# A change to a kernel

A Trainium2 kernel in raw Bass. Each change is traced through the code before it is run; then its result is given, and at the end why.

## The inputs

From the reference program:

~~~python
kernel_name = 'mk_cond_resid_d2_seqx_r4_b7c9f4'
_drawn_inputs = setup_inputs
def setup_inputs(seed: int=0):
    np.random.seed(seed)
    _w = jnp.asarray
    def _rec_inputs():
        import jax
        import jax.numpy as jnp
        _rk = jax.random.key(seed)
        x = -0.000125 + 0.9999 * jax.random.normal(jax.random.fold_in(_rk, 1), (32, 256, 256), jnp.float32)
        _lenS = 256 - jax.random.randint(jax.random.fold_in(_rk, 7), (32,), 0, max(1, 256 // 4) + 1, jnp.int32)
        _lenS2 = 256 - jax.random.randint(jax.random.fold_in(_rk, 8), (32,), 0, max(1, 256 // 4) + 1, jnp.int32)
        cond_1024 = 0.00782532 + 1.00527 * jax.random.normal(jax.random.fold_in(_rk, 11), (32, 256), jnp.float32)
        return (x, cond_1024)
    x, cond_1024 = _rec_inputs()
    def _L0_cond_setup():
        import jax, jax.numpy as jnp
        import numpy as np
        INV_SQRT2 = 0.7071067811865476
        key = jax.random.key(seed)
        k1, k2, k3, k4 = jax.random.split(key, 4)
        B, N, d = (8, 1024, 256)
        scale = 1.0 / np.sqrt(d)
        return {'v': jax.random.normal(k1, (B, N, d), dtype=jnp.float32), 'q_pool': jax.random.normal(k2, (B, d), dtype=jnp.float32), 'W1': jax.random.normal(k3, (d, d), dtype=jnp.float32) * scale, 'b1': jnp.zeros((d,), dtype=jnp.float32), 'W2': jax.random.normal(k4, (d, d), dtype=jnp.float32) * scale, 'b2': jnp.zeros((d,), dtype=jnp.float32)}
    _L0_cond_all = _L0_cond_setup()
    _L0_cond_in = {k: v for k, v in _L0_cond_all.items() if k in ('W1', 'b1', 'W2', 'b2')}
    del _L0_cond_all
    def _L1_cond_setup():
        import jax, jax.numpy as jnp
        import numpy as np
        N, T, D, H = (64, 128, 256, 256)
        key = jax.random.key(seed)
        k1, k2, k3, k4 = jax.random.split(key, 4)
        x = jax.random.normal(k1, (N, T, D), dtype=jnp.float32)
        h0 = jax.random.normal(k2, (N, H), dtype=jnp.float32)
        Wx = jax.random.normal(k3, (D, H), dtype=jnp.float32) / np.sqrt(D)
        Wh = jax.random.normal(k4, (H, H), dtype=jnp.float32) / np.sqrt(H)
        b = jnp.zeros((H,), dtype=jnp.float32)
        return {'x': x, 'h0': h0, 'Wx': Wx, 'Wh': Wh, 'b': b}
    _L1_cond_all = _L1_cond_setup()
    _L1_cond_in = {k: v for k, v in _L1_cond_all.items() if k in ('Wx', 'Wh', 'b')}
    del _L1_cond_all
    return {'x': x, 'cond_1024': cond_1024, 'L0_cond_W1': _L0_cond_in['W1'], 'L0_cond_b1': _L0_cond_in['b1'], 'L0_cond_W2': _L0_cond_in['W2'], 'L0_cond_b2': _L0_cond_in['b2'], 'L1_cond_Wx': _L1_cond_in['Wx'], 'L1_cond_Wh': _L1_cond_in['Wh'], 'L1_cond_b': _L1_cond_in['b']}
def setup_inputs(seed=0):
    import zlib
    import numpy as np
    out = dict(_drawn_inputs(seed))
    spreads = {'L0_cond_b1': (0.0, 0.8), 'L0_cond_b2': (0.0, 0.8), 'L1_cond_b': (0.0, 0.475)}
    factors = {}
    for name, (base, spread) in spreads.items():
        noise = np.random.default_rng([zlib.crc32(name.encode()), seed]).standard_normal(out[name].shape)
        drawn = base * np.exp(spread * noise) if base else spread * noise
        out[name] = jnp.asarray(drawn.astype(out[name].dtype))
    for name, factor in factors.items():
        out[name] = (out[name] * factor).astype(out[name].dtype)
    return out
~~~

## The kernel

This version passes the check below.

~~~python
from contextlib import ExitStack
import concourse.bass as bass
from concourse import mybir
F32 = mybir.dt.float32
BF16 = mybir.dt.bfloat16
ALU = mybir.AluOpType
ACT = mybir.ActivationFunctionType
P = 128
DMA = 16
def build(nc, x, w1_cond, w2, wx, wh, out):
    CHUNKS, HALVES, N = x.shape[1:]
    D = HALVES * P
    B = w1_cond.shape[2] - D - 3
    CS = N // B
    T = CHUNKS * CS
    assert (B, D, T, CS) == (32, 256, 256, 16)
    TURN, PART = 8, 4
    TURNS = T // TURN
    with ExitStack() as ctx:
        def sb(name, shape, dt=F32):
            return ctx.enter_context(nc.sbuf_tensor(name, shape, dt))
        def sem(name):
            return ctx.enter_context(nc.semaphore(name))
        w1_t = sb("w1_t", [P, HALVES, D + B + 3])
        cond_t = w1_t[:, :, D:D + B]
        w2_t = sb("w2_t", [P, HALVES, D])
        wx_sb = sb("wx_sb", [P, HALVES, D])
        wh_sb = sb("wh_sb", [P, HALVES, D])
        half_b = sb("half_b", [P, HALVES, 2])
        ones = sb("ones", [P, P], BF16)
        table_t = sb("table_t", [P, 1])
        z = sb("z", [P, HALVES, B])
        tanh_z = sb("tanh_z", [P, HALVES, B])
        tanh_z2 = sb("tanh_z2", [P, HALVES, B])
        silu2 = sb("silu2", [P, HALVES, B])
        g_t = sb("g_t", [P, HALVES, B])
        x1 = sb("x1", [P, CHUNKS, HALVES, N])
        x_ring = sb("x_ring", [P, HALVES, TURN * B])
        h_ring = sb("h_ring", [P, HALVES, TURN * B])
        bank = [[[ctx.enter_context(nc.psum_tensor(f"bank_{q}{e}{m}", [P, 512], F32)) for m in range(HALVES)]
                 for e in range(2)] for q in range(2)]
        z_ps = [[bank[1][layer][m][:, 256:256 + B] for m in range(HALVES)] for layer in range(2)]
        def z_of(s, m):
            cols = s % PART // 2 * B
            return bank[s // PART][s % 2][m][:, cols:cols + B]
        w1_loaded = [sem(f"w1_loaded_{k}") for k in range(HALVES)]
        w2_loaded = sem("w2_loaded")
        wx_loaded = sem("wx_loaded")
        wh_loaded = sem("wh_loaded")
        x_first_loaded = sem("x_first_loaded")
        x_loaded = [sem(f"x_loaded_{c}") for c in range(CHUNKS)]
        ones_ready = sem("ones_ready")
        half_b_ready = sem("half_b_ready")
        z1_product = sem("z1_product")
        z2_product = sem("z2_product")
        z_ready = sem("z_ready")
        tanh_z1_ready = sem("tanh_z1_ready")
        tanh_z2_ready = sem("tanh_z2_ready")
        silu_ready = sem("silu_ready")
        g_ready = sem("g_ready")
        first_input_ready = sem("first_input_ready")
        input_ready = [sem(f"input_ready_{q}") for q in range(2)]
        z_whole = [sem(f"z_whole_{m}") for m in range(HALVES)]
        h_ready = [[sem(f"h_ready_{s}{m}") for m in range(HALVES)] for s in range(TURN)]
        x1_ready = sem("x1_ready")
        out_ready = sem("out_ready")
        out_stored = sem("out_stored")
        STORES = [(c, 0, CS, (c + 1) * CS // 2) for c in range(CHUNKS - 1)]
        STORES += [(CHUNKS - 1, 0, 8, T // 2 - 4), (CHUNKS - 1, 8, 4, T // 2 - 2), (CHUNKS - 1, 12, 2, T // 2 - 1),
                   (CHUNKS - 1, 14, 1, T // 2), (CHUNKS - 1, 15, 1, T // 2 + 1)]
        FIRST = TURN * B
        block = ctx.enter_context(nc.Block())
        @block.sync
        def _(sp):
            sp.dma_start(w1_t[:, 0, :], w1_cond[:, 0, :]).then_inc(w1_loaded[0], DMA)
            sp.dma_start(w2_t[:], w2).then_inc(w2_loaded, DMA)
            sp.dma_start(x1[:, 0, :, 0:FIRST], x[:, 0, :, 0:FIRST]).then_inc(x_first_loaded, DMA)
            sp.dma_start(wx_sb[:], wx).then_inc(wx_loaded, DMA)
            sp.dma_start(wh_sb[:], wh).then_inc(wh_loaded, DMA)
            sp.dma_start(x1[:, 0, :, FIRST:N], x[:, 0, :, FIRST:N]).then_inc(x_loaded[0], DMA)
            sp.wait_ge(h_ready[5][1], 1)
            for c in range(1, CHUNKS):
                sp.dma_start(x1[:, c, :, :], x[:, c, :, :]).then_inc(x_loaded[c], DMA)
            for c, first, steps, count in STORES:
                sp.wait_ge(out_ready, count)
                cols = slice(first * B, (first + steps) * B)
                sp.dma_start(out[:, c, :, cols], x1[:, c, :, cols]).then_inc(out_stored, DMA)
            sp.wait_ge(out_stored, DMA * len(STORES))
        @block.scalar
        def _(act):
            act.dma_start(w1_t[:, 1, :], w1_cond[:, 1, :]).then_inc(w1_loaded[1], DMA)
            act.wait_ge(ones_ready, 1)
            nc.scalar.activation(table_t[:], ones[:, 0:1], ACT.Tanh)
            act.wait_ge(half_b_ready, 1)
            for m in range(HALVES):
                act.wait_ge(z1_product, m + 1)
                nc.scalar.activation(tanh_z[:, m, :], z_ps[0][m], ACT.Tanh, bias=half_b[:, m, 0:1],
                                     scale=0.5).then_inc(tanh_z1_ready, 1)
                nc.scalar.activation(z[:, m, :], z_ps[0][m], ACT.Identity, bias=w1_t[:, m, D + B:D + B + 1])\
                    .then_inc(z_ready, 1)
            for m in range(HALVES):
                act.wait_ge(z2_product, m + 1)
                nc.scalar.activation(tanh_z2[:, m, :], z_ps[1][m], ACT.Tanh, bias=half_b[:, m, 1:2],
                                     scale=0.25).then_inc(tanh_z2_ready, 1)
            for t in range(T):
                s = t % TURN
                for m in range(HALVES):
                    act.wait_ge(z_whole[m], t + 1)
                    nc.scalar.activation(h_ring[:, m, s * B:(s + 1) * B], z_of(s, m), ACT.Tanh,
                                         bias=w1_t[:, m, D + B + 2:D + B + 3]).then_inc(h_ready[s][m], 1)
        @block.tensor
        def _(pe):
            def by_columns(out, weights, moving, start=False, stop=False):
                for q in range(0, P, 32):
                    done = nc.tensor.matmul(out[q:q + 32], weights[:, q:q + 32], moving,
                                            start=start, stop=stop, skip_group_check=True)
                return done
            def warm_up(n, into):
                for _ in range(n):
                    by_columns(into[:, 256:256 + P], ones[:], ones[:], start=True, stop=True)
            def gate_product(layer, k, m, w_t, operand):
                return by_columns(z_ps[layer][m], w_t[:, k, m * P:(m + 1) * P], operand[:, k, :],
                                  start=(k == 0), stop=(k == HALVES - 1))
            def lay_input(part, e, k, m, opens):
                moving = x_ring[:, k, part * PART * B:(part + 1) * PART * B]\
                    .rearrange("p (s e b) -> p s e b", e=2, b=B)[:, :, e, :]
                into = bank[part][e][m][:, 0:2 * B].rearrange("p (s b) -> p s b", b=B)
                return by_columns(into, wx_sb[:, k, m * P:(m + 1) * P], moving, start=opens)
            def recur(s, k, m, h, start=False):
                return by_columns(z_of(s, m), wh_sb[:, k, m * P:(m + 1) * P], h, start=start, stop=(k == HALVES - 1))
            pe.wait_ge(ones_ready, 1)
            warm_up(22, bank[0][1][0])
            for m in range(HALVES):
                for k in range(HALVES):
                    if m == 0:
                        pe.wait_ge(w1_loaded[k], DMA)
                    done = gate_product(0, k, m, w1_t, cond_t)
                done.then_inc(z1_product, 1)
            warm_up(6, bank[0][1][0])
            pe.wait_ge(w2_loaded, DMA)
            for k in range(HALVES):
                pe.wait_ge(silu_ready, k + 1)
                for m in range(HALVES):
                    done = gate_product(1, k, m, w2_t, silu2)
                    if k == HALVES - 1:
                        done.then_inc(z2_product, 1)
                warm_up(3, bank[0][1][0])
            pe.wait_ge(wh_loaded, DMA)
            for m in range(HALVES):
                for k in range(HALVES):
                    recur(0, k, m, cond_t[:, k, :], start=(k == 0))
            pe.wait_ge(wx_loaded, DMA)
            for m in range(HALVES):
                for k in range(HALVES):
                    if m == 0:
                        pe.wait_ge(first_input_ready, k + 1)
                    done = lay_input(0, 0, k, m, opens=False)
                done.then_inc(z_whole[m], 1)
            pe.wait_ge(first_input_ready, 3)
            for k in range(HALVES):
                for m in range(HALVES):
                    lay_input(0, 1, k, m, opens=(k == 0))
            with nc.Fori(1, TURNS + 1, engines=bass.OrderedEngineSet([pe.engine]), head_slot={pe.engine: 0}) as turn:
                for s in range(TURN):
                    part = 1 - s // PART
                    if s % PART == 0:
                        pe.wait_ge(input_ready[part], turn)
                    for m in range(HALVES):
                        lay_input(part, s % PART // 2, s % 2, m, opens=(s % 2 == 0))
                    for k in range(HALVES):
                        pe.wait_ge(h_ready[s][k], turn)
                        for m in range(HALVES):
                            done = recur((s + 1) % TURN, k, m, h_ring[:, k, s * B:(s + 1) * B])
                            if k == HALVES - 1:
                                done.then_inc(z_whole[m], 1)
        @block.vector
        def _(dve):
            def steps_of(turn, part):
                first = (turn * TURN + part * PART) % CS * B
                return turn * TURN // CS, slice(first, first + PART * B)
            def scale(turn, part, in_place):
                c, cols = steps_of(turn, part)
                raw = x1[:, c, :, cols].rearrange("p k (s b) -> p k s b", b=B)
                ring = x_ring[:, :, part * PART * B:(part + 1) * PART * B].rearrange("p k (s b) -> p k s b", b=B)
                return nc.vector.tensor_tensor(raw if in_place else ring, raw,
                                               g_t[:].unsqueeze(2).to_broadcast([P, HALVES, PART, B]), ALU.mult)
            def scale_first(e, k):
                raw, ring = (a[:, k, 0:PART * B].rearrange("p k (s e b) -> p k s e b", e=2, b=B)[:, :, :, e, :]
                             for a in (x1[:, 0], x_ring))
                halves = raw.shape[1]
                nc.vector.tensor_tensor(ring, raw, g_t[:, k, :].unsqueeze(2).to_broadcast([P, halves, 2, B]), ALU.mult)\
                    .then_inc(first_input_ready, 1)
            def add_out(t, steps=2):
                c, cols = t // CS, slice(t % CS * B, (t % CS + steps) * B)
                s = t % TURN
                nc.vector.tensor_tensor(x1[:, c, :, cols], x1[:, c, :, cols], h_ring[:, :, s * B:(s + steps) * B],
                                        ALU.add).then_inc(out_ready, 1)
            nc.vector.memset(ones[:], 1.0).then_inc(ones_ready, 1)
            for k in range(HALVES):
                dve.wait_ge(w1_loaded[k], DMA)
            nc.vector.tensor_scalar(half_b[:], w1_t[:, :, D + B:D + B + 2], 0.5, None, ALU.mult)\
                .then_inc(half_b_ready, 1)
            for m in range(HALVES):
                dve.wait_ge(z_ready, m + 1)
                dve.wait_ge(tanh_z1_ready, m + 1)
                nc.vector.scalar_tensor_tensor(out=silu2[:, m, :], in0=tanh_z[:, m, :], scalar=1.0, in1=z[:, m, :],
                                               op0=ALU.add, op1=ALU.mult).then_inc(silu_ready, 1)
            dve.wait_ge(x_first_loaded, DMA)
            for m in range(HALVES):
                dve.wait_ge(tanh_z2_ready, m + 1)
                nc.vector.tensor_scalar(g_t[:, m, :], tanh_z2[:, m, :], 0.5, 2.5, ALU.mult, ALU.add)\
                    .then_inc(g_ready, 1)
                dve.wait_ge(g_ready, m + 1)
                scale_first(0, slice(m, m + 1))
            scale_first(1, slice(0, HALVES))
            scale(0, 1, in_place=False).then_inc(input_ready[1], 1)
            dve.wait_ge(first_input_ready, 3)
            scale(0, 0, in_place=True).then_inc(x1_ready, 1)
            dve.wait_ge(input_ready[1], 1)
            scale(0, 1, in_place=True).then_inc(x1_ready, 1)
            for turn in range(TURNS):
                for pair in range(TURN // 2):
                    t = turn * TURN + 2 * pair
                    if turn == 0 and pair % 2 == 0:
                        dve.wait_ge(x1_ready, pair // 2 + 1)
                    if t == T - 2:
                        dve.wait_ge(h_ready[TURN - 2][1], TURNS)
                        add_out(t, steps=1)
                        dve.wait_ge(h_ready[TURN - 1][0], TURNS)
                        dve.wait_ge(h_ready[TURN - 1][1], TURNS)
                        add_out(t + 1, steps=1)
                        break
                    dve.wait_ge(h_ready[2 * pair + 1][1], turn + 1)
                    add_out(t)
                    part = pair // 2
                    if turn + 1 < TURNS:
                        if pair == 0:
                            dve.wait_ge(x_loaded[(turn + 1) * TURN // CS], DMA)
                        if pair % 2 == 0:
                            scale(turn + 1, part, in_place=False).then_inc(input_ready[part], 1)
                        else:
                            dve.wait_ge(input_ready[part], turn + 1 + part)
                            scale(turn + 1, part, in_place=True)
                    elif pair == 0:
                        nc.vector.memset(x_ring[:, :, 0:PART * B], 0.0).then_inc(input_ready[0], 1)
def kernel(**inputs):
    import numpy as np
    import concourse.bacc as bacc
    from concourse.bass_utils import run_bass_kernel_spmd
    def halves_apart(a):
        return np.asarray(a).reshape(2, P, -1).transpose(1, 0, 2)
    steps, features = inputs["x"].shape[1:]
    x = np.transpose(inputs["x"], (2, 1, 0)).reshape(2, P, steps // 16, -1)
    biases = np.stack([inputs["L0_cond_b1"], inputs["L0_cond_b2"], inputs["L1_cond_b"]], axis=1)
    w1_cond = np.concatenate([np.transpose(inputs["L0_cond_W1"]), np.transpose(inputs["cond_1024"]), biases], axis=1)
    laid = {
        "x": x.transpose(1, 2, 0, 3),
        "w1_cond": halves_apart(w1_cond),
        "w2": halves_apart(np.transpose(inputs["L0_cond_W2"])),
        "wx": halves_apart(inputs["L1_cond_Wx"]),
        "wh": halves_apart(inputs["L1_cond_Wh"]),
    }
    nc = bacc.Bacc("TRN2", target_bir_lowering=False, num_devices=1)
    arrays, args = {}, []
    for name, a in laid.items():
        a = np.ascontiguousarray(a)
        arrays[f"in_{name}"] = a
        args.append(nc.dram_tensor(f"in_{name}", a.shape, mybir.dt.from_np(a.dtype), kind="ExternalInput").ap())
    args.append(nc.dram_tensor("out_dram", laid["x"].shape, F32, kind="ExternalOutput").ap())
    build(nc, *args)
    r = run_bass_kernel_spmd(nc, [arrays], core_ids=[0])
    made = r.results[0]["out_dram"].transpose(2, 0, 1, 3).reshape(features, steps, -1)
    return np.ascontiguousarray(np.transpose(made, (2, 1, 0)))
~~~

## The check

Each version is built for the chip and then run in the instruction-level simulator with its race detector on. The run must end, and the outputs must be finite and agree with the reference within bounds. A version can fail by a data race, a semaphore race, a deadlock, NaN or inf, wrong values, a read of memory that it has not written, or a refusal by the build. The simulator fills memory that was never written with NaN and refuses most reads of bytes that still belong to an earlier tile.

## Change 1, to the kernel above

~~~diff
--- before.py
+++ after.py
@@ -7,10 +7,10 @@
 ACT = mybir.ActivationFunctionType
 P = 128
 DMA = 16
-def build(nc, x, w1_cond, w2, wx, wh, out):
+def build(nc, x, w1_cond, w2, wx, wh, b_rows, out):
     CHUNKS, HALVES, N = x.shape[1:]
     D = HALVES * P
-    B = w1_cond.shape[2] - D - 3
+    B = w1_cond.shape[2] - D - 2
     CS = N // B
     T = CHUNKS * CS
     assert (B, D, T, CS) == (32, 256, 256, 16)
@@ -21,13 +21,14 @@
             return ctx.enter_context(nc.sbuf_tensor(name, shape, dt))
         def sem(name):
             return ctx.enter_context(nc.semaphore(name))
-        w1_t = sb("w1_t", [P, HALVES, D + B + 3])
+        w1_t = sb("w1_t", [P, HALVES, D + B + 2])
         cond_t = w1_t[:, :, D:D + B]
         w2_t = sb("w2_t", [P, HALVES, D])
         wx_sb = sb("wx_sb", [P, HALVES, D])
         wh_sb = sb("wh_sb", [P, HALVES, D])
         half_b = sb("half_b", [P, HALVES, 2])
         ones = sb("ones", [P, P], BF16)
+        b_parts = sb("b_parts", [P, D])
         table_t = sb("table_t", [P, 1])
         z = sb("z", [P, HALVES, B])
         tanh_z = sb("tanh_z", [P, HALVES, B])
@@ -37,12 +38,19 @@
         x1 = sb("x1", [P, CHUNKS, HALVES, N])
         x_ring = sb("x_ring", [P, HALVES, TURN * B])
         h_ring = sb("h_ring", [P, HALVES, TURN * B])
-        bank = [[[ctx.enter_context(nc.psum_tensor(f"bank_{q}{e}{m}", [P, 512], F32)) for m in range(HALVES)]
-                 for e in range(2)] for q in range(2)]
-        z_ps = [[bank[1][layer][m][:, 256:256 + B] for m in range(HALVES)] for layer in range(2)]
-        def z_of(s, m):
-            cols = s % PART // 2 * B
-            return bank[s // PART][s % 2][m][:, cols:cols + B]
+        bank_e = [ctx.enter_context(nc.psum_tensor(f"bank_e{q}", [P, 512], F32)) for q in range(2)]
+        bank_l = [[ctx.enter_context(nc.psum_tensor(f"bank_l{q}{e}", [P, 512], F32)) for e in range(2)]
+                  for q in range(2)]
+        gate_bank = [ctx.enter_context(nc.psum_tensor(f"gate_bank_{m}", [P, 512], F32)) for m in range(HALVES)]
+        z_ps = [[gate_bank[m][:, 0:B] for m in range(HALVES)], [bank_l[1][m][:, 256:256 + B] for m in range(HALVES)]]
+        idle_ps = bank_e[1][:, 256:512]
+        def high_half(tile):
+            return tile.bitcast(BF16).rearrange("p (n two) -> p n two", two=2)[:, :, 1]
+        def z_of(s, m, steps=1):
+            part, of = divmod(s, PART)
+            return bank_l[part][of % 2][:, of // 2 * B:(of // 2 + steps) * B] if m else \
+                bank_e[part][:, of * B:(of + steps) * B]
+        b_loaded = sem("b_loaded")
         w1_loaded = [sem(f"w1_loaded_{k}") for k in range(HALVES)]
         w2_loaded = sem("w2_loaded")
         wx_loaded = sem("wx_loaded")
@@ -50,6 +58,8 @@
         x_first_loaded = sem("x_first_loaded")
         x_loaded = [sem(f"x_loaded_{c}") for c in range(CHUNKS)]
         ones_ready = sem("ones_ready")
+        b_cleared = sem("b_cleared")
+        b_ready = sem("b_ready")
         half_b_ready = sem("half_b_ready")
         z1_product = sem("z1_product")
         z2_product = sem("z2_product")
@@ -68,7 +78,7 @@
         STORES = [(c, 0, CS, (c + 1) * CS // 2) for c in range(CHUNKS - 1)]
         STORES += [(CHUNKS - 1, 0, 8, T // 2 - 4), (CHUNKS - 1, 8, 4, T // 2 - 2), (CHUNKS - 1, 12, 2, T // 2 - 1),
                    (CHUNKS - 1, 14, 1, T // 2), (CHUNKS - 1, 15, 1, T // 2 + 1)]
-        FIRST = TURN * B
+        FIRST = PART * B
         block = ctx.enter_context(nc.Block())
         @block.sync
         def _(sp):
@@ -78,17 +88,25 @@
             sp.dma_start(wx_sb[:], wx).then_inc(wx_loaded, DMA)
             sp.dma_start(wh_sb[:], wh).then_inc(wh_loaded, DMA)
             sp.dma_start(x1[:, 0, :, FIRST:N], x[:, 0, :, FIRST:N]).then_inc(x_loaded[0], DMA)
-            sp.wait_ge(h_ready[5][1], 1)
             for c in range(1, CHUNKS):
+                if c == 1:
+                    sp.wait_ge(h_ready[6][1], 1)
+                if c == 2:
+                    sp.wait_ge(h_ready[0][1], 2)
                 sp.dma_start(x1[:, c, :, :], x[:, c, :, :]).then_inc(x_loaded[c], DMA)
             for c, first, steps, count in STORES:
                 sp.wait_ge(out_ready, count)
                 cols = slice(first * B, (first + steps) * B)
                 sp.dma_start(out[:, c, :, cols], x1[:, c, :, cols]).then_inc(out_stored, DMA)
             sp.wait_ge(out_stored, DMA * len(STORES))
+        @block.gpsimd
+        def _(pool):
+            nc.gpsimd.memset(b_parts[:], 0.0).then_inc(b_cleared, 1)
         @block.scalar
         def _(act):
             act.dma_start(w1_t[:, 1, :], w1_cond[:, 1, :]).then_inc(w1_loaded[1], DMA)
+            act.wait_ge(b_cleared, 1)
+            act.dma_start(b_parts[32:97:32, :], b_rows).then_inc(b_loaded, DMA)
             act.wait_ge(ones_ready, 1)
             nc.scalar.activation(table_t[:], ones[:, 0:1], ACT.Tanh)
             act.wait_ge(half_b_ready, 1)
@@ -106,37 +124,43 @@
                 s = t % TURN
                 for m in range(HALVES):
                     act.wait_ge(z_whole[m], t + 1)
-                    nc.scalar.activation(h_ring[:, m, s * B:(s + 1) * B], z_of(s, m), ACT.Tanh,
-                                         bias=w1_t[:, m, D + B + 2:D + B + 3]).then_inc(h_ready[s][m], 1)
+                    nc.scalar.activation(h_ring[:, m, s * B:(s + 1) * B], z_of(s, m), ACT.Tanh)\
+                        .then_inc(h_ready[s][m], 1)
         @block.tensor
         def _(pe):
+            def warm_up(n):
+                for _ in range(n):
+                    nc.tensor.matmul(idle_ps, ones[:], ones[:, 0:1].to_broadcast([P, 256]), start=True, stop=True)
             def by_columns(out, weights, moving, start=False, stop=False):
                 for q in range(0, P, 32):
                     done = nc.tensor.matmul(out[q:q + 32], weights[:, q:q + 32], moving,
                                             start=start, stop=stop, skip_group_check=True)
                 return done
-            def warm_up(n, into):
+            def keep_warm(n):
                 for _ in range(n):
-                    by_columns(into[:, 256:256 + P], ones[:], ones[:], start=True, stop=True)
+                    by_columns(idle_ps, ones[:], ones[:, 0:1].to_broadcast([P, 256]), start=True, stop=True)
             def gate_product(layer, k, m, w_t, operand):
                 return by_columns(z_ps[layer][m], w_t[:, k, m * P:(m + 1) * P], operand[:, k, :],
                                   start=(k == 0), stop=(k == HALVES - 1))
-            def lay_input(part, e, k, m, opens):
-                moving = x_ring[:, k, part * PART * B:(part + 1) * PART * B]\
-                    .rearrange("p (s e b) -> p s e b", e=2, b=B)[:, :, e, :]
-                into = bank[part][e][m][:, 0:2 * B].rearrange("p (s b) -> p s b", b=B)
-                return by_columns(into, wx_sb[:, k, m * P:(m + 1) * P], moving, start=opens)
+            def lay_bias(s, steps, m, opens=True):
+                by_columns(z_of(s, m, steps), high_half(b_parts[:, m * P:(m + 1) * P]), ones[:, 0:steps * B],
+                           start=opens)
+            def lay_input(s, steps, k, m):
+                stride = 2 if m else 1
+                moving = x_ring[:, k, :].rearrange("p (s b) -> p s b", b=B)[:, s:s + (steps - 1) * stride + 1:stride, :]
+                return by_columns(z_of(s, m, steps).rearrange("p (s b) -> p s b", b=B), wx_sb[:, k, m * P:(m + 1) * P],
+                                  moving)
             def recur(s, k, m, h, start=False):
                 return by_columns(z_of(s, m), wh_sb[:, k, m * P:(m + 1) * P], h, start=start, stop=(k == HALVES - 1))
             pe.wait_ge(ones_ready, 1)
-            warm_up(22, bank[0][1][0])
+            warm_up(10)
             for m in range(HALVES):
                 for k in range(HALVES):
                     if m == 0:
                         pe.wait_ge(w1_loaded[k], DMA)
                     done = gate_product(0, k, m, w1_t, cond_t)
                 done.then_inc(z1_product, 1)
-            warm_up(6, bank[0][1][0])
+            keep_warm(2)
             pe.wait_ge(w2_loaded, DMA)
             for k in range(HALVES):
                 pe.wait_ge(silu_ready, k + 1)
@@ -144,29 +168,55 @@
                     done = gate_product(1, k, m, w2_t, silu2)
                     if k == HALVES - 1:
                         done.then_inc(z2_product, 1)
-                warm_up(3, bank[0][1][0])
+            keep_warm(3)
             pe.wait_ge(wh_loaded, DMA)
             for m in range(HALVES):
                 for k in range(HALVES):
                     recur(0, k, m, cond_t[:, k, :], start=(k == 0))
+            pe.wait_ge(b_ready, 2)
+            lay_bias(0, 4, 0, opens=False)
+            lay_bias(0, 2, 1, opens=False)
+            lay_bias(1, 2, 1)
             pe.wait_ge(wx_loaded, DMA)
             for m in range(HALVES):
                 for k in range(HALVES):
                     if m == 0:
                         pe.wait_ge(first_input_ready, k + 1)
-                    done = lay_input(0, 0, k, m, opens=False)
+                    done = lay_input(0, 2 if m else 4, k, m)
                 done.then_inc(z_whole[m], 1)
-            pe.wait_ge(first_input_ready, 3)
             for k in range(HALVES):
-                for m in range(HALVES):
-                    lay_input(0, 1, k, m, opens=(k == 0))
+                lay_input(1, 2, k, 1)
+            def fill(s, turn):
+                if s == 1:
+                    pe.wait_ge(input_ready[1], turn)
+                    lay_bias(4, 4, 0)
+                    lay_input(4, 4, 0, 0)
+                if s == 2:
+                    lay_input(4, 4, 1, 0)
+                    lay_bias(4, 2, 1)
+                if s == 3:
+                    lay_input(4, 2, 0, 1)
+                    lay_input(4, 2, 1, 1)
+                    lay_bias(5, 2, 1)
+                if s == 4:
+                    lay_input(5, 2, 0, 1)
+                    lay_input(5, 2, 1, 1)
+                    lay_bias(0, 4, 0)
+                if s == 5:
+                    pe.wait_ge(input_ready[0], turn)
+                    lay_input(0, 4, 0, 0)
+                    lay_bias(0, 2, 1)
+                    lay_input(0, 2, 0, 1)
+                if s == 6:
+                    lay_input(0, 4, 1, 0)
+                    lay_input(0, 2, 1, 1)
+                if s == 7:
+                    lay_bias(1, 2, 1)
+                    lay_input(1, 2, 0, 1)
+                    lay_input(1, 2, 1, 1)
             with nc.Fori(1, TURNS + 1, engines=bass.OrderedEngineSet([pe.engine]), head_slot={pe.engine: 0}) as turn:
                 for s in range(TURN):
-                    part = 1 - s // PART
-                    if s % PART == 0:
-                        pe.wait_ge(input_ready[part], turn)
-                    for m in range(HALVES):
-                        lay_input(part, s % PART // 2, s % 2, m, opens=(s % 2 == 0))
+                    fill(s, turn)
                     for k in range(HALVES):
                         pe.wait_ge(h_ready[s][k], turn)
                         for m in range(HALVES):
@@ -184,11 +234,9 @@
                 ring = x_ring[:, :, part * PART * B:(part + 1) * PART * B].rearrange("p k (s b) -> p k s b", b=B)
                 return nc.vector.tensor_tensor(raw if in_place else ring, raw,
                                                g_t[:].unsqueeze(2).to_broadcast([P, HALVES, PART, B]), ALU.mult)
-            def scale_first(e, k):
-                raw, ring = (a[:, k, 0:PART * B].rearrange("p k (s e b) -> p k s e b", e=2, b=B)[:, :, :, e, :]
-                             for a in (x1[:, 0], x_ring))
-                halves = raw.shape[1]
-                nc.vector.tensor_tensor(ring, raw, g_t[:, k, :].unsqueeze(2).to_broadcast([P, halves, 2, B]), ALU.mult)\
+            def scale_first(k):
+                raw, ring = (a[:, k, 0:PART * B].rearrange("p (s b) -> p s b", b=B) for a in (x1[:, 0], x_ring))
+                nc.vector.tensor_tensor(ring, raw, g_t[:, k, :].unsqueeze(1).to_broadcast([P, PART, B]), ALU.mult)\
                     .then_inc(first_input_ready, 1)
             def add_out(t, steps=2):
                 c, cols = t // CS, slice(t % CS * B, (t % CS + steps) * B)
@@ -198,31 +246,37 @@
             nc.vector.memset(ones[:], 1.0).then_inc(ones_ready, 1)
             for k in range(HALVES):
                 dve.wait_ge(w1_loaded[k], DMA)
-            nc.vector.tensor_scalar(half_b[:], w1_t[:, :, D + B:D + B + 2], 0.5, None, ALU.mult)\
+            nc.vector.tensor_scalar(half_b[:], w1_t[:, :, D + B:], 0.5, None, ALU.mult)\
                 .then_inc(half_b_ready, 1)
             for m in range(HALVES):
                 dve.wait_ge(z_ready, m + 1)
                 dve.wait_ge(tanh_z1_ready, m + 1)
                 nc.vector.scalar_tensor_tensor(out=silu2[:, m, :], in0=tanh_z[:, m, :], scalar=1.0, in1=z[:, m, :],
                                                op0=ALU.add, op1=ALU.mult).then_inc(silu_ready, 1)
+            dve.wait_ge(b_loaded, DMA)
+            nc.vector.tensor_tensor(b_parts[64:97, :], b_parts[64:97, :], high_half(b_parts[64:97, :]), ALU.subtract)\
+                .then_inc(b_ready, 1)
+            dve.wait_ge(b_ready, 1)
+            nc.vector.tensor_tensor(b_parts[96:97, :], b_parts[96:97, :], high_half(b_parts[96:97, :]), ALU.subtract)\
+                .then_inc(b_ready, 1)
             dve.wait_ge(x_first_loaded, DMA)
             for m in range(HALVES):
                 dve.wait_ge(tanh_z2_ready, m + 1)
                 nc.vector.tensor_scalar(g_t[:, m, :], tanh_z2[:, m, :], 0.5, 2.5, ALU.mult, ALU.add)\
                     .then_inc(g_ready, 1)
                 dve.wait_ge(g_ready, m + 1)
-                scale_first(0, slice(m, m + 1))
-            scale_first(1, slice(0, HALVES))
+                scale_first(m)
+            dve.wait_ge(x_loaded[0], DMA)
             scale(0, 1, in_place=False).then_inc(input_ready[1], 1)
-            dve.wait_ge(first_input_ready, 3)
+            dve.wait_ge(first_input_ready, HALVES)
             scale(0, 0, in_place=True).then_inc(x1_ready, 1)
             dve.wait_ge(input_ready[1], 1)
             scale(0, 1, in_place=True).then_inc(x1_ready, 1)
             for turn in range(TURNS):
                 for pair in range(TURN // 2):
                     t = turn * TURN + 2 * pair
-                    if turn == 0 and pair % 2 == 0:
-                        dve.wait_ge(x1_ready, pair // 2 + 1)
+                    if pair % 2 == 0:
+                        dve.wait_ge(x1_ready, 2 * turn + pair // 2 + 1)
                     if t == T - 2:
                         dve.wait_ge(h_ready[TURN - 2][1], TURNS)
                         add_out(t, steps=1)
@@ -240,7 +294,7 @@
                             scale(turn + 1, part, in_place=False).then_inc(input_ready[part], 1)
                         else:
                             dve.wait_ge(input_ready[part], turn + 1 + part)
-                            scale(turn + 1, part, in_place=True)
+                            scale(turn + 1, part, in_place=True).then_inc(x1_ready, 1)
                     elif pair == 0:
                         nc.vector.memset(x_ring[:, :, 0:PART * B], 0.0).then_inc(input_ready[0], 1)
 def kernel(**inputs):
@@ -251,14 +305,16 @@
         return np.asarray(a).reshape(2, P, -1).transpose(1, 0, 2)
     steps, features = inputs["x"].shape[1:]
     x = np.transpose(inputs["x"], (2, 1, 0)).reshape(2, P, steps // 16, -1)
-    biases = np.stack([inputs["L0_cond_b1"], inputs["L0_cond_b2"], inputs["L1_cond_b"]], axis=1)
-    w1_cond = np.concatenate([np.transpose(inputs["L0_cond_W1"]), np.transpose(inputs["cond_1024"]), biases], axis=1)
+    gate_b = np.stack([inputs["L0_cond_b1"], inputs["L0_cond_b2"]], axis=1)
+    w1_cond = np.concatenate([np.transpose(inputs["L0_cond_W1"]), np.transpose(inputs["cond_1024"]), gate_b], axis=1)
+    b = np.asarray(inputs["L1_cond_b"])
     laid = {
         "x": x.transpose(1, 2, 0, 3),
         "w1_cond": halves_apart(w1_cond),
         "w2": halves_apart(np.transpose(inputs["L0_cond_W2"])),
         "wx": halves_apart(inputs["L1_cond_Wx"]),
         "wh": halves_apart(inputs["L1_cond_Wh"]),
+        "b_rows": np.stack([b, b, b]),
     }
     nc = bacc.Bacc("TRN2", target_bir_lowering=False, num_devices=1)
     arrays, args = {}, []
~~~

### Trace

1. The diff, hunk by hunk.
- `build` gains `b_rows`; `B` and `w1_t` drop the third bias column.
- New SBUF `b_parts` [128, 256] fp32.
- PSUM is relaid as `bank_e[2]`, `bank_l[2][2]`, `gate_bank[2]`; new `z_ps`, `idle_ps`, `high_half`, `z_of`.
- New semaphores `b_loaded`, `b_cleared`, `b_ready`.
- `FIRST = PART * B`; chunk loads are gated by `h_ready[6][1]` and `h_ready[0][1]`.
- GpSimd zeroes `b_parts`; ACT loads rows `32:97:32`; the step Tanh loses its bias.
- PE: new `warm_up`, `keep_warm`, `lay_bias`, `lay_input`, prologue, `fill`.
- DVE: bias split, new `scale_first`, `x_loaded[0]` wait, `x1_ready` counted every turn.
- Host: `b_rows` is three copies of `b`.

2. Space and shapes. PSUM holds 2 + 4 + 2 = 8 banks, exactly full. `w1_cond` has 256 + 32 + 2 columns, so B = 32, and `w1_t[:, :, D + B:]` has the 2 columns of `half_b`. `b_rows` is last in `laid`, matching the signature.

3. The bias load. `b_parts[32:97:32, :]` names partitions 32, 64, 96, shape [3, 256], equal to `b_rows`. Is a partition step of 32 legal? The Trainium skill, "SBUF — State Buffer", restricts dim 0 to one-row steps for compute engines, and the DMA form of the rule concerns later dims. Here a DMA steps in dim 0, from which its partition is taken; whether it accepts 32 there, the Trainium skill does not say. This stays open as a build risk. Order: `act.wait_ge(b_cleared, 1)` precedes the DMA, `dve.wait_ge(b_loaded, DMA)` precedes the split.

4. The split. `high_half` takes the odd bf16 element, the upper half of each fp32 word. The first subtract covers partitions 64 to 96 (33 partitions, rows 65 to 95 zero from the memset) and leaves r1 = b − hi(b) in rows 64 and 96. After `dve.wait_ge(b_ready, 1)` row 96 becomes r1 − hi(r1). Both inputs start on the same partition, and each element reads its own word. `lay_bias` contracts 128 rows of `high_half(b_parts)` against `ones`: hi(b) + hi(r1) + hi(r2), about 24 bits of b. PE has `pe.wait_ge(b_ready, 2)`. Both operands are bf16, the weights start 2 bytes into a word with step 2, which is element-aligned, and `ones[:, 0:4*B]` is 128 columns wide.

5. Prologue banks. Layer 1 uses `gate_bank[m]`; layer 2 uses `bank_l[1][m]`, columns 256:288; `idle_ps` is in `bank_e[1]`, which ACT first reads at t = 4. PE next writes `bank_l[1][0]` at s = 2 and `bank_l[1][1]` at s = 3 of turn 1, after `h_ready[1][k]`; those Tanh ran behind the `tanh_z2` reads in ACT's strict FIFO, and `first_input_ready` also follows `tanh_z2_ready`. No overlap remains.

6. Prologue accumulation. The Trainium skill, "PSUM — Partial Sum Buffer", says a start clears the written-bits of the whole bank on the written quadrants, and a later matmul overwrites where a bit is clear. `recur(0, 0, 0, start=True)` opens `bank_e[0]` columns 0:32. `lay_bias(0, 4, 0, opens=False)` adds on 0:32 and overwrites 32:128. `recur(0, 0, 1)` opens `bank_l[0][0]`; `lay_bias(0, 2, 1, opens=False)` adds on 0:32 and overwrites 32:64. The simulator follows those bits; one matmul mixing add and overwrite is not new, since the passing `lay_input(0, 0, ...)` with `opens=False` over 0:64 had the same mix, there on fp32 operands. The rule is per column, so sums are right. `lay_bias(1, 2, 1)` opens `bank_l[0][1]`.

7. Index maps. For m = 1, s = 0 covers steps 0, 2 (slice 0:3:2) in columns 0:32, 32:64; `z_of(2, 1)` gives `bank_l[0][0]` 32:64. s = 1 gives steps 1, 3; s = 4 steps 4, 6 in `bank_l[1][0]`; s = 5 steps 5, 7 (5:8:2). For m = 0, `z_of(4, 0, 4)` is `bank_e[1]` 0:128, steps 4 to 7. Each group gets bias first, then k = 0 and k = 1.

8. Does PE write a bank while ACT reads it? At `fill(s)` PE has seen `h_ready[s-1][0]` and `[1]`, and has released `z_whole` for step s, so ACT may read `z_of(s, 0)` and `z_of(s, 1)`.
- s = 1: writes `bank_e[1]`; ACT reads `bank_e[0]`, `bank_l[0][1]`.
- s = 2: `bank_e[1]`, `bank_l[1][0]`; reads `bank_e[0]`, `bank_l[0][0]`.
- s = 3: `bank_l[1][*]`; reads `bank_e[0]`, `bank_l[0][1]`.
- s = 4: `bank_l[1][1]`, `bank_e[0]`; reads `bank_e[1]`, `bank_l[1][0]`.
- s = 5: `bank_e[0]`, `bank_l[0][0]`; reads `bank_e[1]`, `bank_l[1][1]`.
- s = 6: the same writes; reads `bank_e[1]`, `bank_l[1][0]`.
- s = 7: `bank_l[0][1]`; reads `bank_e[1]`, `bank_l[1][1]`.
All are disjoint, and each opened bank's last read (step 3 for `bank_e[0]`, step 7 for `bank_e[1]`) is already awaited. The prologue `lay_input(1, 2, k, 1)` writes `bank_l[0][1]` while step 0 reads other banks.

9. `recur(s+1, k=0, m)` runs after `h_ready[s][0]` only, while ACT may still read `z_of(s, 1)`. m = 0 writes `bank_e`, whose step-s read is the awaited one. m = 1 writes the `bank_l` of opposite parity: s = 0 reads `[0][0]`, writes `[0][1]`; s = 3 reads `[0][1]`, writes `[1][0]`; s = 7 reads `[1][1]`, writes `[0][0]`. In the loop every group is laid before its recur.

10. `x_ring` part 0. PE turn n reads it at s = 5, 6, 7 after `input_ready[0] >= n`. DVE turn τ = n − 1, pair 0, raises it to τ + 1 after `h_ready[1][1] >= τ + 1`. Is the overwrite behind PE's s = 7 reads of the previous turn, or the prologue reads? That Tanh of step 1 waited on `z_whole[1]`, raised by the recur at s = 0 after those reads; the Trainium skill, "TensorE: Matmul & The Clock Gate", states that matmuls complete in program order. The last turn gets 32 from the memset.

11. Part 1. PE reads at s = 1 to 4 after `input_ready[1] >= n`; counts are 1 from the prologue and τ + 2 from pair 2, so 32 at τ = 30. DVE overwrites at pair 2 after `h_ready[5][1] >= τ + 1`, which follows the recur at s = 4, issued after `fill(4)`. At s = 1 the awaited count is already raised in the previous turn's pair 2, which needs only step 5, so no cycle forms. The next increment of either semaphore follows PE passing its wait.

12. `x1_ready`. The prologue gives 2; turn τ adds one at pairs 1 and 3 for τ ≤ 30, total 64. Pair 0 needs 2τ + 1: τ = 1 needs 3, raised at τ = 0 pair 1. Pair 2 needs 2τ + 2: τ = 31 needs 64, reached. `first_input_ready` totals 2, matching PE's `k + 1` and `HALVES`; the wait for 3 is gone on both engines.

13. Loads. `x_first_loaded` covers columns 0:128, all that `scale_first` reads; `dve.wait_ge(x_loaded[0], DMA)` guards part 1. Chunk 1 waits for step 6 and is needed at τ = 1, pair 0 (index 16 // 16). Chunk 2 waits for step 8 and is needed at τ = 3. Steps 6 and 8 depend on chunk 0 only.

14. Weighing. No deadlock, bank conflict or wrong sum was found. Open risks are the partition-stepped DMA and the strided bf16 weights at build. The riskiest new access is `lay_bias(0, 4, 0)` reopening `bank_e[0]` at s = 4, closed by `pe.wait_ge(h_ready[s][k], turn)` at s = 3. The version is expected to pass.

Verdict before the run: it passes the check (chance of passing: 80 in 100).

### Result

The version passed the check. It also gave the right result on a Trainium2 chip.

## Why change 1 passed

A near version failed with a data race:

~~~text
PsumBankConflict: PSUM bank conflict (core 0): Activation READ(bank_e0) and the earlier PE WRITE(bank_e0) both use PSUM bank 0, partitions 0-31, and nothing orders them: the earlier instruction is PE instruction #107 and engine Activation is only synchronized with PE instructions through #98.
Prior Instruction I-1281 :  PE Matmult out=[dt.float32@bank_e0_set+32:[[512, 32], [1, 96]]] in=[dt.float32@x_ring_set+32:[[512, 128], [1, 96]], dt.float32@wx_sb_set:[[512, 128], [1, 32]]] start_tensor_calc=False stop_tensor_calc=False tile_size=(128, 32) tile_position=(0, 0) 
[cut]
~~~

From that version to this one (the hunks that bear on the fault; 2 others are left out):

~~~diff
--- before.py
+++ after.py
@@ -183,10 +183,7 @@
                     if m == 0:
                         pe.wait_ge(first_input_ready, k + 1)
-                    if m == 1 and k == 0:
-                        pe.wait_ge(first_input_ready, 3)
-                    done = lay_input(0, 1 + m, k, m)
+                    done = lay_input(0, 2 if m else 4, k, m)
                 done.then_inc(z_whole[m], 1)
             for k in range(HALVES):
-                lay_input(1, 3, k, 0)
                 lay_input(1, 2, k, 1)
             def fill(s, turn):
@@ -238,8 +235,7 @@
                 return nc.vector.tensor_tensor(raw if in_place else ring, raw,
                                                g_t[:].unsqueeze(2).to_broadcast([P, HALVES, PART, B]), ALU.mult)
-            def scale_first(first, steps, k):
-                cols = slice(first * B, (first + steps) * B)
-                raw, ring = (a[:, k, cols].rearrange("p k (s b) -> p k s b", b=B) for a in (x1[:, 0], x_ring))
-                nc.vector.tensor_tensor(ring, raw, g_t[:, k, :].unsqueeze(2).to_broadcast(list(raw.shape)), ALU.mult)\
+            def scale_first(k):
+                raw, ring = (a[:, k, 0:PART * B].rearrange("p (s b) -> p s b", b=B) for a in (x1[:, 0], x_ring))
+                nc.vector.tensor_tensor(ring, raw, g_t[:, k, :].unsqueeze(1).to_broadcast([P, PART, B]), ALU.mult)\
                     .then_inc(first_input_ready, 1)
             def add_out(t, steps=2):
@@ -270,9 +266,8 @@
                     .then_inc(g_ready, 1)
                 dve.wait_ge(g_ready, m + 1)
-                scale_first(0, 1, slice(m, m + 1))
-            scale_first(1, PART - 1, slice(0, HALVES))
+                scale_first(m)
             dve.wait_ge(x_loaded[0], DMA)
             scale(0, 1, in_place=False).then_inc(input_ready[1], 1)
-            dve.wait_ge(first_input_ready, 3)
+            dve.wait_ge(first_input_ready, HALVES)
             scale(0, 0, in_place=True).then_inc(x1_ready, 1)
             dve.wait_ge(input_ready[1], 1)
~~~

The tightest place is the prologue around `done.then_inc(z_whole[m], 1)`, which releases the first step Tanh to read `z_of(0, 0)`, columns 0:32 of `bank_e[0]`. The deciding rule is in the Trainium skill, "PSUM — Partial Sum Buffer": two engines collide on one bank × 32-partition quadrant even at disjoint columns. The message agrees.

`done = lay_input(0, 2 if m else 4, k, m)` keeps the rule. All four steps, columns 0:128 of `bank_e[0]`, are written before `z_whole[0]` rises. `scale_first(m)` scales all four steps first, so the wait `first_input_ready >= k + 1` covers the wider read.

The near version laid only step 0 there, then ran `lay_input(1, 3, k, 0)` after the increment. That call writes 3 × 32 = 96 columns from column 32, which matches I-1281: `bank_e0_set+32`, `[1, 96]`, moving operand `x_ring_set+32`. The Activation read is likely the Tanh for t = 0, m = 0, which waits only on `z_whole[0]`.

`lay_input(1, 2, k, 1)` still follows the increments in the passing version. It writes `bank_l[0][1]`, which step 0 does not read; its first Tanh, t = 1, waits for `z_whole[1]` to reach 2, raised by a later matmul. The near version on a chip: not run.

The trace in hindsight. Step 8 decided it: it set PE's writes against ACT's reads bank by bank, and found that the prologue's `lay_input(1, 2, k, 1)` writes `bank_l[0][1]` while step 0 reads other banks. The trace never singled out the `4` in `lay_input(0, 2 if m else 4, k, m)`, and step 14 ranked the s = 4 reopening of `bank_e[0]` as riskiest; the near version broke in the prologue instead. The build and the right result on the chip settle both open doubts for this kernel: the DMA into `b_parts[32:97:32, :]` (step 3) and the step-2 bf16 weights from `high_half` (steps 4 and 14).

To carry over. When a change packs several steps into one PSUM bank, list every matmul issued after the increment that releases a reader, prologue included, and check that none writes that bank and quadrant until the reader's semaphore has been awaited; disjoint columns give no protection.
